# A change to a kernel

A Trainium2 kernel in Tile for eight cores. Each change is traced through the code before it is run; then its result is given, and at the end why.

## The inputs

From the reference program:

~~~python
kernel_name = 'mk_hybrid_d1_jaxref_r8_991441'
~~~

The reference program's inputs, by name, type and shape, before any split over the cores:

~~~text
L0_attn_a_x: bfloat16 [8, 512, 128]
L0_attn_a_Wq: bfloat16 [128, 128]
L0_attn_a_bq: bfloat16 [128]
L0_attn_a_Wk: bfloat16 [128, 128]
L0_attn_a_bk: bfloat16 [128]
L0_attn_a_Wv: bfloat16 [128, 128]
L0_attn_a_bv: bfloat16 [128]
L0_attn_a_Wo: bfloat16 [128, 128]
L0_attn_a_bo: bfloat16 [128]
L0_attn_b_head_mask: bfloat16 [16]
L0_attn_b_qkv_w: bfloat16 [384, 128]
L0_attn_b_qkv_b: bfloat16 [384]
L0_attn_b_fc_w: bfloat16 [128, 128]
L0_attn_b_fc_b: bfloat16 [128]
L0_ffn_router_scale: bfloat16 [128]
L0_ffn_router_w: bfloat16 [128, 8]
L0_ffn_gating_w: bfloat16 [8, 2, 256, 128]
L0_ffn_linear_w: bfloat16 [8, 256, 128]
L0_ffn_per_expert_scale: bfloat16 [8]
~~~

## The kernel

This version passes the check below. Lines that stand in the diff are not repeated here, as marked.

~~~python
import numpy as np
import ml_dtypes
from concourse import mybir
import concourse.bass as bass
BF = mybir.dt.bfloat16
F32 = mybir.dt.float32
FR = mybir.dt.float32r
H = mybir.dt.float16
I32 = mybir.dt.int32
U32 = mybir.dt.uint32
A = mybir.AluOpType
AF = mybir.ActivationFunctionType
AX = mybir.AxisListType
PSUM = bass.MemoryType.PSUM
ACT = mybir.EngineType.Activation
def input_shard_spec():
    return {"L0_attn_a_x": (("core_a", "core_b", "hbm"), None, None)}
def _bf(a):
    return np.ascontiguousarray(a.astype(ml_dtypes.bfloat16))
def _tables():
    p = np.arange(128)
    ident = np.eye(128)
    stk = (p[:, None] % 32 == p[None, :] % 32) * 1.0
    bmask = (p[:, None] // 32 == p[None, :] // 32) * 1.0
    gsel = np.zeros((128, 4, 16))
    for kt in range(4):
        gsel[p, kt, 4 * kt + p // 32] = 1.0
    rowm = (p[:, None] % 32 // 8 == np.arange(4)[None, :]) * 1.0
    iota = np.tile(np.arange(8.0), (128, 1))
    main = np.concatenate([ident, stk, bmask, gsel.reshape(128, 64), rowm, iota], axis=1)
    gselT = gsel.transpose(2, 1, 0).reshape(16, 512)
    sel8 = np.zeros((16, 8, 128))
    for e in range(8):
        sel8[e, e, :] = 1.0
    small = np.concatenate([gselT, sel8.reshape(16, 1024)], axis=1)
    return _bf(main), _bf(small)
def kernel(tc, ins, outs):
    nc = tc.nc
    out = outs[0]
    x = ins["L0_attn_a_x"]
    t_main, t_small = _tables()
    d_main = nc.inline_tensor(t_main, name="tab_main")
    d_small = nc.inline_tensor(t_small, name="tab_small")
    V, S_, PE, G = nc.vector, nc.scalar, nc.tensor, nc.gpsimd
    with nc.allow_low_precision("bf16 operands"), tc.tile_pool(name="cs", bufs=1) as cs, tc.tile_pool(
        name="sb", bufs=2
# ... lines 47 to 53 stand in the diff
        def misc(shape, dt, name):
            return pm.tile(shape, dt, name=name, tag="misc")
        cache = {}
        def T(name, shape, dt):
            if name not in cache:
                cache[name] = cs.tile(shape, dt, name=name)
            return cache[name]
        def bcast(ap, n):
# ... lines 62 to 67 stand in the diff
        nc.scalar.dma_start_transpose(out=wT[:, 0, :], in_=ins["L0_attn_a_Wq"][:, :])
        nc.scalar.dma_start_transpose(out=wT[:, 1, :], in_=ins["L0_attn_a_Wk"][:, :])
        tabm = cs.tile([128, t_main.shape[1]], BF, name="tabm")
        nc.gpsimd.dma_start(out=tabm[:], in_=d_main[:])
        bqc = cs.tile([128, 1], BF, name="bqc")
        nc.sync.dma_start(out=bqc[:], in_=ins["L0_attn_a_bq"].rearrange("(p o) -> p o", o=1))
        wo = cs.tile([128, 128], BF, name="wo")
        nc.sync.dma_start(out=wo[:], in_=ins["L0_attn_a_Wo"][:, :])
        S_.preload_act_table_set("natural_log_exp_and_others")
        nc.scalar.dma_start_transpose(out=wT[:, 2, :], in_=ins["L0_attn_a_Wv"][:, :])
        tabs = cs.tile([16, t_small.shape[1]], BF, name="tabs")
        nc.gpsimd.dma_start(out=tabs[:], in_=d_small[:])
        bvc = cs.tile([128, 1], BF, name="bvc")
        nc.sync.dma_start(out=bvc[:], in_=ins["L0_attn_a_bv"].rearrange("(p o) -> p o", o=1))
        rows = cs.tile([1, 1024], BF, name="rows")
        o_bo, o_qb, o_fb, o_hm, o_pe = 256, 384, 768, 896, 912
        def row_load(off, n):
# ... lines 85 to 101 stand in the diff
        row_load(o_fb, "attn_b_fc_b")
        row_load(o_hm, "attn_b_head_mask")
        qkvT = cs.tile([128, 384], BF, name="qkvT")
        nc.sync.dma_start_transpose(out=qkvT[:], in_=ins["L0_attn_b_qkv_w"][:, :])
        fcT = cs.tile([128, 128], BF, name="fcT")
        nc.sync.dma_start_transpose(out=fcT[:], in_=ins["L0_attn_b_fc_w"][:, :])
        ident = tabm[:, 0:128]
        stk = tabm[:, 128:256]
        bmask = tabm[:, 256:384]
        ones = cs.tile([1, 128], BF, name="ones")
        V.memset(ones[:], 1.0)
        mhalf = cs.tile([128, 4], F32, name="mhalf")
        V.memset(mhalf[:], -0.5)
        econst = cs.tile([128, 4], F32, name="econst")
        V.memset(econst[:], 2.718281828459045)
        id32 = cs.tile([128, 128], F32, name="id32")
        G.tensor_copy(out=id32[:], in_=ident)
        gself = cs.tile([128, 64], FR, name="gself")
        G.tensor_copy(out=gself[:], in_=tabm[:, 384:448])
        gsel = lambda kt: gself[:, 16 * kt : 16 * kt + 16]
        gselT = cs.tile([16, 512], FR, name="gselT")
        G.tensor_copy(out=gselT[:], in_=tabs[:, 0:512])
        idh = cs.tile([128, 128], H, name="idh")
        G.tensor_copy(out=idh[:], in_=ident)
        rowm = cs.tile([128, 4], F32, name="rowm")
        iota = cs.tile([128, 8], F32, name="iota")
        def ln_norm(xs, n, tag, want_rms=False, act=False):
            st = sb.tile([128, n, 6], F32, name="st", tag="st" + tag)
            mv = sb.tile([128, n, 2], F32, name="mv", tag="mv" + tag)
            ve = sb.tile([128, n], F32, name="ve", tag="ve" + tag)
            rs = sb.tile([128, n], F32, name="rs", tag="rs" + tag)
            xn = sb.tile([128, n, 128], F32, name="xn", tag="xn" + tag)
            for t in range(n):
                V.bn_stats(st[:, t, :], xs[:, t, :])
            for t in range(n):
                V.bn_aggr(mv[:, t, :], st[:, t, :])
            V.tensor_scalar(ve[:], mv[:, :, 1], 1e-5, None, A.add)
            if act:
                lv = sb.tile([128, n], F32, name="lv", tag="lv" + tag)
                S_.activation(lv[:], ve[:], AF.Ln)
                S_.activation(rs[:], lv[:], AF.Exp, scale=-0.5)
            else:
                G.tensor_tensor(rs[:], ve[:], mhalf[:, 0:n], A.pow)
            for t in range(n):
                V.tensor_scalar(xn[:, t, :], xs[:, t, :], mv[:, t, 0:1], rs[:, t : t + 1], A.subtract, A.mult)
            rms = None
            if want_rms:
                r2 = sb.tile([128, n], F32, name="r2", tag="r2" + tag)
                rms = sb.tile([128, n], F32, name="rms", tag="rms" + tag)
                V.tensor_tensor(r2[:], rs[:], rs[:], A.mult)
                V.tensor_tensor(r2[:], r2[:], mv[:, :, 1], A.mult)
                V.tensor_scalar(r2[:], r2[:], 1e-6, None, A.add)
                G.tensor_tensor(rms[:], r2[:], mhalf[:, 0:n], A.pow)
            return xn, rms
        def transposed(xn, n, ps):
# ... lines 157 to 169 stand in the diff
                PE.transpose(pt[:, 512 * h + 128 * t : 512 * h + 128 * t + 128], xn[:, 2 * h + t, :], id32[:])
        xTr = [cs.tile([128, 256], FR, name="xTr%d" % h) for h in range(2)]
# ... lines 172 to 177 stand in the diff
            PE.matmul(pg[:, 512 * h : 512 * h + 256], lhsT=AW[:], rhs=xTr[h][:], start=True, stop=True)
# ... lines 179 to 185 stand in the diff
                PE.matmul(ps[:, 256 * kt : 256 * kt + 256], lhsT=xTr[kt // 2][:, 128 * (kt % 2) : 128 * (kt % 2) + 128], rhs=gT[h][:], start=True, stop=True)
# ... lines 187 to 198 stand in the diff
            lnD = cs.tile([16, 256], F32, name="lnD%d" % h)
# ... lines 200 to 224 stand in the diff
        G.tensor_scalar(pes[:], bb[:, 128:136], 1.0 / 64.0, None, A.mult)
        rwf = cs.tile([128, 8], F32, name="rwf")
        rscf = cs.tile([128, 1], F32, name="rscf")
        G.tensor_copy(out=rscf[:], in_=rsc[:])
# ... lines 229 to 235 stand in the diff
            for kt in range(4):
                PE.matmul(ppf, lhsT=stk, rhs=W[:, kt, :], start=(kt == 0), stop=False)
            for i in range(2):
# ... lines 239 to 244 stand in the diff
                    PE.matmul(py[64 * i : 64 * i + 64, t, :], lhsT=PTm[:, i, t:128:2], rhs=vA[:, 2 * h + i, :], start=True, stop=True)
# ... lines 246 to 251 stand in the diff
            V.tensor_copy(out=xT[:], in_=pt[:])
            x32 = T("x32" + tag, [128, 256], F32)
            if x32_act is None:
                V.tensor_copy(out=x32[:], in_=pt[:])
            else:
                x32_act.append(lambda: S_.copy(x32[:], pt[:]))
            return xT, x32, rms
        def router(x32, rms, tag, late=False):
            pl = misc([128, 2, 8], F32, "pl")
            for t in range(2):
                PE.matmul(pl[:, t, :], lhsT=x32[:, 128 * t : 128 * t + 128], rhs=rwf[:], start=True, stop=True)
            l = pl
            m8 = sb.tile([128, 2, 8], F32, name="m8", tag="m8")
            i8 = sb.tile([128, 2, 8], U32, name="i8", tag="i8")
            for t in range(2):
                V.max(m8[:, t, :], l[:, t, :])
            d = sb.tile([128, 2], F32, name="d", tag="d")
            V.tensor_tensor(d[:], m8[:, :, 1], m8[:, :, 0], A.subtract)
            V.tensor_tensor(d[:], d[:], rms[:], A.mult)
            e2 = sb.tile([128, 2], F32, name="e2", tag="e2")
            G.tensor_tensor(e2[:], econst[:, 0:2], d[:], A.pow)
            for t in range(2):
                V.max_index(i8[:, t, :], m8[:, t, :], l[:, t, :])
            i8f = sb.tile([128, 2, 2], F32, name="i8f", tag="i8f")
            V.tensor_copy(out=i8f[:], in_=i8[:, :, 0:2])
            mk = sb.tile([128, 2, 2, 8], F32, name="mk", tag="mk")
            for k in range(2):
                V.tensor_tensor(mk[:, k], bcast(iota[:], 2), bcast_in(i8f[:, :, k], 8), A.is_equal)
                V.tensor_tensor(mk[:, k], mk[:, k], bcast(pes[:], 2), A.mult)
            r12 = sb.tile([128, 2, 2], F32, name="r12", tag="r12")
            V.tensor_scalar(r12[:, 1], e2[:], 1.0, None, A.add)
            V.reciprocal(r12[:, 0], r12[:, 1])
            V.tensor_tensor(r12[:, 1], r12[:, 0], e2[:], A.mult)
            for k in range(2):
                V.tensor_tensor(mk[:, k], mk[:, k], bcast_in(r12[:, k], 8), A.mult)
            cb = sb.tile([128, 2, 8], H, name="cb", tag="cb")
            V.tensor_tensor(cb[:], mk[:, 0], mk[:, 1], A.add)
            cl = sb.tile([128, 2, 4], F32, name="cl", tag="cl")
# ... lines 290 to 301 stand in the diff
                self.gs, self.xs, self.ps = {}, {}, {}
                self.n = 0
                self.stop = 31
            def gate0(self, pr):
                p0 = big("p0")
                for ee in range(2):
                    for hh in range(2):
                        PE.matmul(p0[:, 512 * ee + 256 * hh : 512 * ee + 256 * hh + 256], lhsT=gwT[:, 2 * pr + ee, 0, 128 * hh : 128 * hh + 128], rhs=self.xT[:], start=True, stop=True)
                g = ep.tile([128, 1024], H, name="g", tag="g", bufs=8)
                S_.activation(g[:], p0[:], AF.Gelu_apprx_tanh)
                self.gs[pr] = g
            def scale(self, q, cT, act):
                pcb = big("pcb")
                for ee in range(4):
                    e = 4 * q + ee
                    PE.matmul(pcb[:, 256 * ee : 256 * ee + 256], lhsT=tabs[0:8, 512 + 128 * e : 640 + 128 * e], rhs=cT[:], start=True, stop=True)
                x_ = ep.tile([128, 4, 256], H, name="xs", tag="xs", bufs=4)
                if act:
                    cs_ = ep.tile([128, 4, 256], H, name="cbs", tag="cbs", bufs=2)
                    S_.copy(cs_[:].rearrange("p a b -> p (a b)"), pcb[:])
                    V.tensor_tensor(x_[:], bcast(self.xT[:], 4), cs_[:], A.mult)
# ... lines 323 to 328 stand in the diff
                    e = 2 * pr + ee
                    rhs = self.xT[:] if late else self.xs[e // 4][:, e % 4, :]
                    for hh in range(2):
                        PE.matmul(p1[:, 512 * ee + 256 * hh : 512 * ee + 256 * hh + 256], lhsT=gwT[:, e, 1, 128 * hh : 128 * hh + 128], rhs=rhs, start=True, stop=True)
                if hold:
                    s = ep.tile([128, 1024], H, name="p1s", tag="p1s", bufs=4)
                    V.tensor_copy(out=s[:], in_=p1[:])
                    self.ps[pr] = s
                else:
                    self.ps[pr] = p1
            def late(self, pr):
                if pr == 0:
                    self.py = big("py")
                    self.stop = 15
                h = ep.tile([128, 1024], H, name="h", tag="h", bufs=4)
                V.scalar_tensor_tensor(h[:], self.ps[pr][:], 1.0 / 64.0, self.gs[pr][:], A.mult, A.mult)
                for ee in range(2):
                    for t in range(2):
                        o = 512 * t + 128 * (2 * pr + ee)
                        for hh in range(2):
                            PE.matmul(
                                self.py[:, o : o + 128],
                                lhsT=h[:, 512 * ee + 256 * hh + 128 * t : 512 * ee + 256 * hh + 128 * t + 128],
                                rhs=lw[:, 2 * pr + ee, hh, :],
                                start=(hh == 0),
                                stop=(hh == 1),
                            )
            def combine(self, xin, cl):
                r = sb.tile([128, 2, 128], F32, name="lc", tag="lc")
                for e in range(4):
                    for t in range(2):
                        o = 512 * t + 128 * e
                        V.scalar_tensor_tensor(r[:, t, :], self.py[:, o : o + 128], cl[:, t, e : e + 1], xin[:, t, :] if e == 0 else r[:, t, :], A.mult, A.add)
                return r
            def down(self, pr):
                if self.n == 0:
                    self.acc = pa.tile([128, 2, 128], F32, name="acc", tag="acc")
                h = ep.tile([128, 1024], H, name="h", tag="h", bufs=4)
                V.tensor_tensor(h[:], self.gs[pr][:], self.ps[pr][:], A.mult)
                for ee in range(2):
                    for hh in range(2):
                        for t in range(2):
                            PE.matmul(
                                self.acc[:, t, :],
                                lhsT=h[:, 512 * ee + 256 * hh + 128 * t : 512 * ee + 256 * hh + 128 * t + 128],
                                rhs=lw[:, 2 * pr + ee, hh, :],
                                start=(self.n == 0),
                                stop=(self.n == self.stop),
                                skip_group_check=True,
                            )
                            self.n += 1
            def finish(self, xin, xout):
                V.scalar_tensor_tensor(xout[:], self.acc[:], 64.0, xin[:], A.mult, A.add)
        x3 = [cs.tile([128, 2, 128], F32, name="x3_%d" % h) for h in range(2)]
        x3b = [cs.tile([128, 2, 128], F32, name="x3b_%d" % h) for h in range(2)]
        qT = [cs.tile([128, 256], H, name="qT%d" % h) for h in range(2)]
        km = [cs.tile([128, 4, 256], H, name="km%d" % h) for h in range(2)]
        vB = [cs.tile([128, 2, 16, 9], H, name="vB%d" % h) for h in range(2)]
        cols = cs.tile([128, 8], F32, name="cols")
        fcb = cs.tile([128, 128], F32, name="fcb")
        qkvv = cs.tile([128, 3, 128], BF, name="qkvv")
        def b_consts():
            for h in range(2):
                G.memset(vB[h][:], 1.0)
            G.tensor_copy(out=rowm[:], in_=tabm[:, 448:452])
            for c in range(3):
                G.tensor_copy(out=qkvv[:, c].rearrange("d (h r) -> d h r", r=8), in_=qkvT[:].rearrange("d (h c r) -> d c h r", c=3, r=8)[:, c])
            qbv = rows[:, o_qb : o_qb + 384].rearrange("o (h c r) -> o c h r", c=3, r=8)
            qbr = cs.tile([1, 4, 128], BF, name="qbr")
            for c in range(3):
                G.tensor_copy(out=qbr[:, c].rearrange("o (h r) -> o h r", r=8), in_=qbv[:, c])
            G.tensor_copy(out=qbr[:, 3].rearrange("o (h r) -> o h r", r=8), in_=bcast_in(rows[:, o_hm : o_hm + 16], 8))
            pc = misc([128, 512], F32, "pc")
            for c in range(4):
                PE.matmul(pc[:, 2 + c : 3 + c], lhsT=qbr[:, c, :], rhs=ones[:, 0:1], start=True, stop=True)
            PE.matmul(pc[:, 128:256], lhsT=ones[:], rhs=rows[:, o_fb : o_fb + 128], start=True, stop=True)
# ... lines 405 to 417 stand in the diff
            for t in range(2):
                PE.matmul(pq[:, 512 + 128 * t : 640 + 128 * t], lhsT=xT[:, 128 * t : 128 * t + 128], rhs=qkvv[:, 2], start=True, stop=True)
            V.tensor_scalar(qT[h][:], pq[:, 0:256], cols[:, 2:3], cols[:, 6:7], A.add, A.mult)
            kT = sb.tile([128, 256], H, name="kT", tag="kT")
            V.tensor_scalar(kT[:], pq[:, 256:512], cols[:, 3:4], cols[:, 5:6], A.add, A.mult)
            for i in range(4):
# ... lines 424 to 477 stand in the diff
            V.tensor_tensor(x4[hq][:], x3b[hq][:], pf[:], A.add)
        z = [cs.tile([128, 2, 128], BF, name="z%d" % h) for h in range(2)]
        every = [cs.tile([128, 8, 256], BF, name="every%d" % h) for h in range(2)]
        def gather(h):
            with tc.collective(replica_groups=[list(range(8))], shared_outs=[every[h][:]], sems=1) as cc:
                (recv,) = cc.sems
                cc.remote_dma_broadcast_einops(every[h][:], z[h][:].rearrange("p a b -> p (a b)"), remote_sem=recv, repeat="R p f -> S p R f")
                cc.wait_inc(recv, 16, acquire=[every[h][:]])
            for r in range(0, 8, 4):
# ... lines 487 to 576 stand in the diff
        gather(0)
        m1.gate0(1)
        m1.gate1(1, late=True)
        m1.late(0)
# ... lines 581 to 586 stand in the diff
            m1.gate1(pr)
            m1.down(pr)
        m1.finish(lc, z[1])
        gather(1)
~~~

## The check

Each version is built for the chip and then run in the instruction-level simulator with its race detector on. The run must end, and the outputs must be finite and agree with the reference within bounds. A version can fail by a data race, a semaphore race, a deadlock, NaN or inf, wrong values, a read of memory that it has not written, or a refusal by the build. The simulator fills memory that was never written with NaN and refuses most reads of bytes that still belong to an earlier tile. Tile gives a tile its slot at its first write; tiles of one tag take their slots in the order in which the code first writes them, while other ready work may be reordered; a deadlock over slots is found when the kernel is built.

## Change 1, to the kernel above

~~~diff
--- before.py
+++ after.py
@@ -47,7 +47,7 @@
     ) as sb, tc.tile_pool(name="ep", bufs=6) as ep, tc.tile_pool(name="pb", bufs=3, space=PSUM) as pb, tc.tile_pool(
         name="pa", bufs=1, space=PSUM
     ) as pa, tc.tile_pool(name="pm", bufs=1, space=PSUM) as pm, tc.manual_schedule(
-        engines={ACT, mybir.EngineType.SP}
+        engines={ACT, mybir.EngineType.SP, mybir.EngineType.PE}
     ):
         def big(name):
             return pb.tile([128, 1024], F32, name=name, tag="big")
@@ -62,6 +62,12 @@
             return ap.unsqueeze(1).to_broadcast([ap.shape[0], n, ap.shape[1]])
         def bcast_in(ap, n):
             return ap.unsqueeze(len(ap.shape)).to_broadcast(list(ap.shape) + [n])
+        zer = cs.tile([128, 512], BF, name="zer")
+        V.memset(zer[:], 0.0)
+        def warm(n, w=512):
+            p = big("wm")
+            for _ in range(n):
+                PE.matmul(p[:, 0:w], lhsT=zer[:, 0:128], rhs=zer[:, 0:w], start=True, stop=True)
         xa = cs.tile([128, 4, 128], BF, name="xa")
         nc.sync.dma_start(out=xa[:], in_=x[0].rearrange("(t p) d -> p t d", p=128))
         wT = cs.tile([128, 3, 128], BF, name="wT")
@@ -85,17 +91,17 @@
             src = ins["L0_" + n][:]
             nc.sync.dma_start(out=rows[:, off : off + src.shape[0]], in_=src.rearrange("(o n) -> o n", o=1))
         row_load(o_bo, "attn_a_bo")
+        row_load(o_pe, "ffn_per_expert_scale")
         xr = cs.tile([128, 2, 2, 128], BF, name="xr")
         nc.sync.dma_start(out=xr[:], in_=x[0].rearrange("(h p t) d -> p h t d", h=2, t=2))
+        rw0 = cs.tile([128, 8], BF, name="rw0")
+        nc.sync.dma_start(out=rw0[:], in_=ins["L0_ffn_router_w"][:, :])
+        rsc = cs.tile([128, 1], BF, name="rsc")
+        nc.sync.dma_start(out=rsc[:], in_=ins["L0_ffn_router_scale"].rearrange("(p o) -> p o", o=1))
         gwT = cs.tile([128, 8, 2, 256], BF, name="gwT")
         nc.sync.dma_start_transpose(
             out=gwT[:].rearrange("p e g h -> p (e g h)"), in_=ins["L0_ffn_gating_w"].rearrange("e g h d -> (e g h) d")
         )
-        row_load(o_pe, "ffn_per_expert_scale")
-        rw0 = cs.tile([128, 8], BF, name="rw0")
-        nc.sync.dma_start(out=rw0[:], in_=ins["L0_ffn_router_w"][:, :])
-        rsc = cs.tile([128, 1], BF, name="rsc")
-        nc.sync.dma_start(out=rsc[:], in_=ins["L0_ffn_router_scale"].rearrange("(p o) -> p o", o=1))
         lw = cs.tile([128, 8, 2, 128], BF, name="lw")
         nc.sync.dma_start(out=lw[:], in_=ins["L0_ffn_linear_w"].rearrange("e (k p) d -> p e k d", p=128))
         row_load(o_qb, "attn_b_qkv_b")
@@ -157,13 +163,15 @@
             for t in range(n):
                 PE.transpose(ps[:, 128 * t : 128 * t + 128], xn[:, t, :], id32[:])
         xn, _ = ln_norm(xa, 4, "a", act=True)
+        warm(14)
         pw = misc([128, 512], F32, "pw")
         PE.matmul(pw[:, 0:128], lhsT=wT[:, 0, :], rhs=wT[:, 1, :], start=True, stop=True)
         PE.matmul(pw[:, 256:257], lhsT=wT[:, 1, :], rhs=bqc[:], start=True, stop=True)
         AW = cs.tile([128, 128], FR, name="AW")
-        V.tensor_copy(out=AW[:], in_=pw[:, 0:128])
+        S_.copy(AW[:], pw[:, 0:128])
         u = cs.tile([128, 1], F32, name="u")
-        V.tensor_copy(out=u[:], in_=pw[:, 256:257])
+        S_.copy(u[:], pw[:, 256:257])
+        warm(4)
         pt = big("ptA")
         for h in range(2):
             for t in range(2):
@@ -172,6 +180,7 @@
         x32a = cs.tile([128, 2, 256], F32, name="x32a")
         V.tensor_copy(out=xTr[0][:], in_=pt[:, 0:256])
         S_.copy(xTr[1][:], pt[:, 512:768])
+        warm(1)
         gT = [cs.tile([128, 256], FR, name="gT%d" % h) for h in range(2)]
         pg = big("pg")
         for h in range(2):
@@ -179,7 +188,18 @@
         V.tensor_scalar(gT[0][:], pg[:, 0:256], u[:], None, A.add)
         S_.activation(gT[1][:], pg[:, 512:768], AF.Identity, bias=u[:])
         V.tensor_copy(out=x32a[:], in_=pt[:].rearrange("p (h c) -> p h c", h=2)[:, :, 0:256])
-        Es = []
+        pw2 = misc([128, 512], F32, "pw2")
+        bv16 = cs.tile([128, 1], BF, name="bv16")
+        G.tensor_scalar(bv16[:], bvc[:], 16.0, None, A.mult)
+        PE.matmul(pw2[:, 0:128], lhsT=wT[:, 2, :], rhs=wo[:], start=True, stop=True)
+        PE.matmul(pw2[:, 128:256], lhsT=bvc[:].to_broadcast([128, 128]), rhs=wo[:], start=True, stop=False)
+        PE.matmul(pw2[:, 128:256], lhsT=bv16[:].to_broadcast([128, 128]), rhs=wo[:], start=False, stop=False)
+        PE.matmul(pw2[:, 128:256], lhsT=ones[:], rhs=rows[:, o_bo : o_bo + 128], start=False, stop=True)
+        PE.matmul(pw2[:, 256:264], lhsT=ones[:], rhs=rows[:, o_pe : o_pe + 8], start=True, stop=True)
+        Wvo = cs.tile([128, 128], F32, name="Wvo")
+        bb = cs.tile([128, 136], F32, name="bb")
+        S_.copy(Wvo[:], pw2[:, 0:128])
+        Es, Ws = [], []
         for h in range(2):
             ps = big("psA")
             for kt in range(4):
@@ -187,12 +207,12 @@
             E = cs.tile([128, 4, 256], FR, name="EA%d" % h)
             S_.activation(E[:].rearrange("p a b -> p (a b)"), ps[:], AF.Exp, scale=float(128.0 ** -0.5))
             Es.append(E)
-        PE.matmul(pw[:, 128:256], lhsT=wT[:, 2, :], rhs=wo[:], start=True, stop=True)
-        Wvo = cs.tile([128, 128], F32, name="Wvo")
-        S_.copy(Wvo[:], pw[:, 128:256])
-        vA = cs.tile([128, 4, 128], F32, name="vA")
-        Ws = []
-        for h in range(2):
+        V.tensor_copy(out=bb[:], in_=pw2[:, 128:264])
+        pv = big("pv")
+        def pv_mm(ts):
+            for t in ts:
+                PE.matmul(pv[:, 128 * t : 128 * t + 128], lhsT=x32a[:, t // 2, 128 * (t % 2) : 128 * (t % 2) + 128], rhs=Wvo[:], start=True, stop=True)
+        def denom(h):
             pd = misc([16, 256], F32, "pd")
             for kt in range(4):
                 PE.matmul(pd[:], lhsT=gsel(kt), rhs=Es[h][:, kt, :], start=(kt == 0), stop=(kt == 3))
@@ -200,25 +220,23 @@
             S_.activation(lnD[:], pd[:], AF.Ln)
             R = cs.tile([16, 256], FR, name="R%d" % h)
             S_.activation(R[:], lnD[:], AF.Exp, scale=-1.0)
+            return R
+        def weights(h, R):
             pr = big("prA")
             for kt in range(4):
                 PE.matmul(pr[:, 256 * kt : 256 * kt + 256], lhsT=gselT[:, 128 * kt : 128 * kt + 128], rhs=R[:], start=True, stop=True)
             W = cs.tile([128, 4, 256], H, name="WA%d" % h)
             V.tensor_tensor(W[:].rearrange("p a b -> p (a b)"), Es[h][:].rearrange("p a b -> p (a b)"), pr[:], A.mult)
             Ws.append(W)
-        pv = big("pv")
-        for t in range(4):
-            PE.matmul(pv[:, 128 * t : 128 * t + 128], lhsT=x32a[:, t // 2, 128 * (t % 2) : 128 * (t % 2) + 128], rhs=Wvo[:], start=True, stop=True)
+        vA = cs.tile([128, 4, 128], F32, name="vA")
+        pv_mm((0,))
+        R0 = denom(0)
+        pv_mm((1, 2))
+        R1 = denom(1)
+        weights(0, R0)
+        pv_mm((3,))
         S_.copy(vA[:].rearrange("p a b -> p (a b)"), pv[:, 0:512])
-        pbias = misc([128, 512], F32, "pbias")
-        bv16 = cs.tile([128, 1], BF, name="bv16")
-        G.tensor_scalar(bv16[:], bvc[:], 16.0, None, A.mult)
-        PE.matmul(pbias[:, 0:128], lhsT=bvc[:].to_broadcast([128, 128]), rhs=wo[:], start=True, stop=False)
-        PE.matmul(pbias[:, 0:128], lhsT=bv16[:].to_broadcast([128, 128]), rhs=wo[:], start=False, stop=False)
-        PE.matmul(pbias[:, 0:128], lhsT=ones[:], rhs=rows[:, o_bo : o_bo + 128], start=False, stop=True)
-        PE.matmul(pbias[:, 128:136], lhsT=ones[:], rhs=rows[:, o_pe : o_pe + 8], start=True, stop=True)
-        bb = cs.tile([128, 136], F32, name="bb")
-        S_.copy(bb[:], pbias[:, 0:136])
+        weights(1, R1)
         xrb = cs.tile([128, 2, 2, 128], F32, name="xrb")
         G.tensor_tensor(xrb[:].rearrange("p h t d -> p (h t) d"), xr[:].rearrange("p h t d -> p (h t) d"), bcast(bb[:, 0:128], 4), A.add)
         pes = cs.tile([128, 8], F32, name="pes")
@@ -229,7 +247,7 @@
         G.tensor_scalar(rwf[:], rw0[:], rscf[:], float(128.0 ** -0.5), A.mult, A.mult)
         G.tensor_copy(out=iota[:], in_=tabm[:, 452:460])
         x2 = [cs.tile([128, 2, 128], F32, name="x2_%d" % h) for h in range(2)]
-        def a_out(h):
+        def a_pool(h):
             W = Ws[h]
             pp = pa.tile([128, 2, 128], F32, name="pp", tag="acc")
             ppf = pp[:].rearrange("p a b -> p (a b)")
@@ -239,6 +257,8 @@
                 PE.matmul(pp[:, i, :], lhsT=ident, rhs=W[:, 2 * h + i, 128 * i : 128 * i + 128], start=False, stop=(i == 1))
             PTm = T("PTm%d" % h, [128, 2, 128], F32)
             V.tensor_tensor(PTm[:], pp[:], bcast(bmask, 2), A.mult)
+            return PTm
+        def a_out(h, PTm):
             py = misc([128, 2, 128], F32, "py")
             for t in range(2):
                 for i in range(2):
@@ -246,6 +266,8 @@
             V.tensor_tensor(x2[h][:], xrb[:, h], py[:], A.add)
         def ffn_ln(xin, tag, act=False, x32_act=None):
             xn, rms = ln_norm(xin, 2, tag, True, act)
+            return lambda: ffn_tr(xn, rms, tag, x32_act)
+        def ffn_tr(xn, rms, tag, x32_act):
             pt = misc([128, 256], F32, "ptf")
             transposed(xn, 2, pt)
             xT = T("xT" + tag, [128, 256], H)
@@ -290,12 +312,14 @@
             if late:
                 V.tensor_tensor(cl[:], mk[:, 0, :, 0:4], mk[:, 1, :, 0:4], A.add)
                 V.tensor_scalar(cl[:], cl[:], 4096.0, None, A.mult)
+            return cl, lambda: router_t(cb, tag)
+        def router_t(cb, tag):
             pct = misc([8, 256], H, "pct")
             for t in range(2):
                 PE.transpose(pct[:, 128 * t : 128 * t + 128], cb[:, t, :], idh[:])
             cT = T("cT" + tag, [8, 256], H)
             V.tensor_copy(out=cT[:], in_=pct[:])
-            return cT, cl
+            return cT
         class Main:
             def __init__(self, xT, tag):
                 self.xT, self.tag = xT, tag
@@ -323,6 +347,16 @@
                 else:
                     V.tensor_tensor(x_[:], bcast(self.xT[:], 4), pcb[:].rearrange("p (a b) -> p a b", a=4), A.mult)
                 self.xs[q] = x_
+            def scale_m(self, q, cT):
+                pcb = misc([128, 512], F32, "pcbm")
+                for ee in range(2):
+                    e = 2 * q + ee
+                    PE.matmul(pcb[:, 256 * ee : 256 * ee + 256], lhsT=tabs[0:8, 512 + 128 * e : 640 + 128 * e], rhs=cT[:], start=True, stop=True)
+                if q % 2 == 0:
+                    self.xs[q // 2] = ep.tile([128, 4, 256], H, name="xs", tag="xs", bufs=4)
+                x_ = self.xs[q // 2]
+                o = 2 * (q % 2)
+                V.tensor_tensor(x_[:, o : o + 2, :], bcast(self.xT[:], 2), pcb[:].rearrange("p (a b) -> p a b", a=2), A.mult)
             def gate1(self, pr, hold=False, late=False):
                 p1 = big("p1")
                 for ee in range(2):
@@ -405,13 +439,17 @@
             V.tensor_copy(out=cols[:, 2:6], in_=pc[:, 2:6])
             V.tensor_copy(out=fcb[:], in_=pc[:, 128:256])
             G.tensor_scalar(cols[:, 6:7], cols[:, 5:6], float(8.0 ** -0.5), None, A.mult)
-        def qkv_half(h):
+        def qkv_ln(h):
             xn, _ = ln_norm(x3[h], 2, "q")
             G.tensor_tensor(x3b[h][:], x3[h][:], bcast(fcb[:], 2), A.add)
+            return xn
+        def qkv_tr(h, xn):
             pt = misc([128, 256], F32, "ptq")
             transposed(xn, 2, pt)
             xT = T("xTq%d" % h, [128, 256], H)
             V.tensor_copy(out=xT[:], in_=pt[:])
+            return xT
+        def qkv_mm(h, xT):
             pq = big("pq")
             PE.matmul(pq[:, 0:256], lhsT=qkvv[:, 0], rhs=xT[:], start=True, stop=True)
             PE.matmul(pq[:, 256:512], lhsT=qkvv[:, 1], rhs=xT[:], start=True, stop=True)
@@ -424,54 +462,61 @@
                 V.tensor_scalar(km[h][:, i, :], kT[:], rowm[:, i : i + 1], None, A.mult)
             V.tensor_copy(out=vB[h][:, :, :, 0:8], in_=pq[:, 512:768].rearrange("p (t h r) -> p t h r", t=2, r=8))
         x4 = [cs.tile([128, 2, 128], F32, name="x4_%d" % h) for h in range(2)]
-        def b_half(hq, res):
-            av = pa.tile([128, 2, 16, 9], F32, name="av", tag="acc")
-            first = True
-            for kt in range(4):
-                kh, kk = kt // 2, kt % 2
-                for gp in range(2):
-                    for ip in range(2):
-                        ps = big("psB")
-                        for i in range(2):
-                            for g in range(2):
-                                gg = 2 * gp + g
-                                PE.matmul(
-                                    ps[:, 512 * g + 256 * i : 512 * g + 256 * i + 256],
-                                    lhsT=km[kh][32 * gg : 32 * gg + 32, 2 * ip + i, 128 * kk : 128 * kk + 128],
-                                    rhs=qT[hq][32 * gg : 32 * gg + 32, :],
-                                    start=True,
-                                    stop=True,
-                                )
-                        E = ep.tile([128, 2, 2, 256], BF, name="EB", tag="EB")
-                        S_.activation(E[:].rearrange("p a b c -> p (a b c)"), ps[:], AF.Exp)
-                        for g in range(2):
-                            for i in range(2):
-                                hd = 4 * (2 * gp + g) + 2 * ip + i
-                                for qt in range(2):
-                                    last = kt == 3 and gp == 1 and ip == 1 and g == 1 and i == 1 and qt == 1
-                                    PE.matmul(
-                                        av[:, qt, hd, :],
-                                        lhsT=E[:, g, i, 128 * qt : 128 * qt + 128],
-                                        rhs=vB[kh][:, kk, hd, :],
-                                        start=first,
-                                        stop=last,
-                                        skip_group_check=True,
-                                    )
-                                    first = False
-                        yield
+        units = [(hq, kt, gp, ip) for hq in range(2) for kt in range(4) for gp in range(2) for ip in range(2)]
+        EB, AVT = {}, {}
+        def b_s(u):
+            hq, kt, gp, ip = units[u]
+            kh, kk = kt // 2, kt % 2
+            ps = big("psB")
+            for i in range(2):
+                for g in range(2):
+                    gg = 2 * gp + g
+                    PE.matmul(
+                        ps[:, 512 * g + 256 * i : 512 * g + 256 * i + 256],
+                        lhsT=km[kh][32 * gg : 32 * gg + 32, 2 * ip + i, 128 * kk : 128 * kk + 128],
+                        rhs=qT[hq][32 * gg : 32 * gg + 32, :],
+                        start=True,
+                        stop=True,
+                    )
+            E = ep.tile([128, 2, 2, 256], BF, name="EB", tag="EB", bufs=6)
+            S_.activation(E[:].rearrange("p a b c -> p (a b c)"), ps[:], AF.Exp)
+            EB[u] = E
+        def b_av(u):
+            hq, kt, gp, ip = units[u]
+            kh, kk = kt // 2, kt % 2
+            if u % 16 == 0:
+                AVT[hq] = pa.tile([128, 2, 16, 9], F32, name="av", tag="acc")
+            av = AVT[hq]
+            n = 0
+            for g in range(2):
+                for i in range(2):
+                    hd = 4 * (2 * gp + g) + 2 * ip + i
+                    for qt in range(2):
+                        PE.matmul(
+                            av[:, qt, hd, :],
+                            lhsT=EB[u][:, g, i, 128 * qt : 128 * qt + 128],
+                            rhs=vB[kh][:, kk, hd, :],
+                            start=(u % 16 == 0 and n == 0),
+                            stop=(u % 16 == 15 and n == 7),
+                            skip_group_check=True,
+                        )
+                        n += 1
+        def b_norm(hq):
+            av = AVT[hq]
             rec = sb.tile([128, 2, 16], F32, name="rec", tag="rec")
             V.reciprocal(rec[:], av[:, :, :, 8])
             on = sb.tile([128, 2, 16, 8], H, name="on", tag="on")
             for qt in range(2):
                 V.tensor_tensor(on[:, qt], av[:, qt, :, 0:8], bcast_in(rec[:, qt, :], 8), A.mult)
-            res.append(on)
-            yield
+            return on
         def b_out(hq, on):
             pot = misc([128, 256], H, "pot")
             for qt in range(2):
                 PE.transpose(pot[:, 128 * qt : 128 * qt + 128], on[:, qt].rearrange("p h r -> p (h r)"), idh[:])
             oT = sb.tile([128, 256], H, name="oT", tag="oT")
             V.tensor_scalar(oT[:], pot[:], cols[:, 4:5], cols[:, 5:6], A.add, A.mult)
+            return oT
+        def b_fc(hq, oT):
             pf = misc([128, 2, 128], F32, "pf")
             for qt in range(2):
                 PE.matmul(pf[:, qt, :], lhsT=oT[:, 128 * qt : 128 * qt + 128], rhs=fcT[:], start=True, stop=True)
@@ -487,90 +532,114 @@
                 nc.sync.dma_start(
                     out=out[r : r + 4].rearrange("r (h p t) d -> h p r (t d)", h=2, t=2)[h], in_=every[h][:, r : r + 4, :]
                 )
-        def steps(g, n):
-            for _ in range(n):
-                next(g)
-        a_out(0)
         act_q = []
+        P0 = a_pool(0)
+        P1 = a_pool(1)
+        a_out(0, P0)
         f0 = ffn_ln(x2[0], "f0", act=True, x32_act=act_q)
+        a_out(1, P1)
+        f1 = ffn_ln(x2[1], "f1", x32_act=act_q)
         S_.preload_act_table_set("gelu_apprx_tanh_and_others")
+        warm(6)
+        xTf0, x32f0, rms0 = f0()
         act_q.pop()()
-        m0 = Main(f0[0], "f0")
+        warm(3)
+        m0 = Main(xTf0, "f0")
         m0.gate0(0)
-        c0, cl0 = router(f0[1], f0[2], "f0", late=True)
-        a_out(1)
+        cl0, rt0 = router(x32f0, rms0, "f0", late=True)
         m0.gate1(0, late=True)
         m0.gate0(1)
-        f1 = ffn_ln(x2[1], "f1", x32_act=act_q)
         m0.gate1(1, late=True)
+        xTf1, x32f1, rms1 = f1()
         m0.gate0(2)
+        act_q.pop()()
         m0.late(0)
-        act_q.pop()()
+        _, rt1 = router(x32f1, rms1, "f1")
         m0.gate0(3)
+        c0 = rt0()
         m0.late(1)
         m0.scale(1, c0, True)
-        c1, _ = router(f1[1], f1[2], "f1")
+        m1 = Main(xTf1, "f1")
+        m1.gate0(0)
+        c1 = rt1()
         lc = m0.combine(x2[0], cl0)
-        m1 = Main(f1[0], "f1")
-        m1.gate0(0)
-        for pr in range(2, 4):
-            m0.gate1(pr)
-            m0.down(pr)
+        m0.gate1(2)
+        m1.gate0(1)
+        m0.gate1(3)
+        m0.down(2)
+        m1.scale(0, c1, True)
+        m0.down(3)
         m0.finish(lc, x3[0])
-        m1.scale(0, c1, True)
+        xq0 = qkv_ln(0)
         b_consts()
-        m1.gate0(1)
-        qkv_half(0)
+        m1.gate0(2)
         m1.gate1(0)
         m1.scale(1, c1, True)
-        m1.gate0(2)
+        m1.gate1(1)
         m1.down(0)
-        m1.gate1(1)
         m1.gate0(3)
+        S_.preload_act_table_set("exp_and_others")
+        xTq0 = qkv_tr(0, xq0)
         m1.down(1)
-        S_.preload_act_table_set("exp_and_others")
-        r0, r1 = [], []
-        b0 = b_half(0, r0)
-        b1 = b_half(1, r1)
+        qkv_mm(0, xTq0)
         m1.gate1(2)
+        m1.gate1(3)
         m1.down(2)
-        m1.gate1(3)
         m1.down(3)
         m1.finish(x2[1], x3[1])
-        steps(b0, 2)
-        qkv_half(1)
-        steps(b0, 15)
-        steps(b1, 1)
-        b_out(0, r0[0])
-        steps(b1, 2)
-        g0 = ffn_ln(x4[0], "g0")
-        steps(b1, 3)
-        c0, _ = router(g0[1], g0[2], "g0")
-        m0 = Main(g0[0], "g0")
-        steps(b1, 6)
-        m0.scale(0, c0, False)
-        steps(b1, 1)
-        m0.scale(1, c0, False)
-        steps(b1, 1)
-        m0.gate1(0, hold=True)
-        steps(b1, 3)
-        b_out(1, r1[0])
-        S_.preload_act_table_set("gelu_apprx_tanh_and_others")
-        g1 = ffn_ln(x4[1], "g1", x32_act=act_q)
-        m0.gate0(0)
-        m0.gate1(1, hold=True)
+        xq1 = qkv_ln(1)
+        st = {}
+        def fill(u):
+            if u == 1:
+                st["xq"] = qkv_tr(1, xq1)
+            elif u == 2:
+                qkv_mm(1, st["xq"])
+            elif u == 15:
+                st["on"] = b_norm(0)
+            elif u == 16:
+                st["oT"] = b_out(0, st["on"])
+            elif u == 17:
+                b_fc(0, st["oT"])
+                st["f"] = ffn_ln(x4[0], "g0")
+            elif u == 20:
+                st["g0"] = st["f"]()
+            elif u == 21:
+                _, st["rt"] = router(st["g0"][1], st["g0"][2], "g0")
+            elif u == 25:
+                st["c0"] = st["rt"]()
+                st["m0"] = Main(st["g0"][0], "g0")
+            elif u in (26, 27, 28, 29):
+                st["m0"].scale_m(u - 26, st["c0"])
+        b_s(0)
+        b_s(1)
+        for u in range(32):
+            if u + 2 < 32:
+                b_s(u + 2)
+            if u == 31:
+                S_.preload_act_table_set("gelu_apprx_tanh_and_others")
+                m0 = st["m0"]
+                m0.gate0(0)
+                m0.gate1(0)
+            b_av(u)
+            fill(u)
+        on1 = b_norm(1)
         m0.gate0(1)
-        m0.gate1(2, hold=True)
+        oT1 = b_out(1, on1)
+        m0.gate1(1)
+        b_fc(1, oT1)
+        f1 = ffn_ln(x4[1], "g1", x32_act=act_q)
+        m0.gate0(2)
         m0.down(0)
-        m0.gate0(2)
-        m0.gate1(3, hold=True)
+        m0.gate1(2)
         m0.down(1)
         m0.gate0(3)
+        xTg1, x32g1, rms1 = f1()
         act_q.pop()()
+        m0.gate1(3)
         m0.down(2)
-        m1 = Main(g1[0], "g1")
+        m1 = Main(xTg1, "g1")
         m1.gate0(0)
-        c1, cl1 = router(g1[1], g1[2], "g1", late=True)
+        cl1, rt1 = router(x32g1, rms1, "g1", late=True)
         m1.gate1(0, late=True)
         m0.down(3)
         m0.finish(x4[0], z[0])
@@ -581,6 +650,7 @@
         m1.gate0(2)
         m1.late(1)
         m1.gate0(3)
+        c1 = rt1()
         m1.scale(1, c1, False)
         lc = m1.combine(x4[1], cl1)
         for pr in range(2, 4):
~~~

### Trace

**Step 1. The hunks in order.**
- `engines={ACT, ...SP, ...PE}`: PE joins the manually scheduled engines.
- `zer` [128,512] BF and `warm`: adds unread "wm" tiles of tag "big" (3 slots, 2 banks each).
- Loads: `row_load(o_pe, ...)`, `rw0` and `rsc` move ahead of the `gwT` transpose on the sync queue.
- Start of attention A: `warm(14)`, `warm(4)`, `warm(1)`; `AW` and `u` are copied by `S_`.
- New `pw2` (tag misc, 1 slot) takes over Wvo, the bias sums and the expert-scale broadcast; `bb` comes from columns 128:264.
- `denom`, `weights` and `pv_mm` split the old loop.
- `a_pool`/`a_out`, `ffn_ln`/`ffn_tr` and `router`/`router_t` are splits that return lambdas or tiles.
- `scale_m`: misc PSUM, half of an `xs` tile per call.
- `qkv_half` becomes `qkv_ln`, `qkv_tr` and `qkv_mm`.
- `b_half` becomes `b_s`, `b_av` and `b_norm` over 32 units; `b_out` is split into `b_out` and `b_fc`.
- The main sequence is rewritten; at the tail, `c1 = rt1()` is added before `m1.scale(1, c1, False)`.

**Step 2. `warm`.** Is `zer` written first? `V.memset(zer[:], 0.0)` precedes every call. One matmul writes 512 fp32, one bank, which the Trainium skill's PSUM page allows. Nothing reads "wm", so its slot frees after its last matmul.

**Step 3. `pw2` operands and shapes.** The reads are `wT[:, 2]`, `wo`, `bvc`, `bv16`, `ones`, `rows[o_bo]` and `rows[o_pe]`. The DMAs, the memset of `ones` and `G.tensor_scalar(bv16[:], bvc[:], ...)` all stand earlier. Columns 128:264 are 136 wide, and `bb` is [128,136]: the bias is in 0:128 and the scale in 128:136, as `pes` reads it. Could the `start=True` on 256:264 spoil the accumulation in 128:256? A start clears bits, not data, and that group has already had `stop=True`. Values hold.

**Step 4. "big" slots in attention A with PE in order.** The order is wm, wm, ptA, wm, pg, psA0, psA1, pv, prA0, prA1. psA0 follows the third wm. ptA is released by the V copy `x32a` and pg by `gT`, neither needing later PE work. pv stays live until `S_.copy(vA...)`, which needs `pv_mm((3,))`. Before that, PE issues `weights(0, R0)`, needing one slot for prA0 beside pv; the psA slots free after their Exps. ACT order is Exp, Exp, Ln, Exp, Ln, Exp, copy vA: no cycle. The misc order pw, pw2, pd, pd likewise waits only on readers that precede.

**Step 5. "acc", one slot.** `a_pool(1)` waits for the `PTm0` multiply, which is V work depending only on `a_pool(0)`. Later: m0.acc is read by `finish`, m1.acc by `finish`, av0 by `b_norm(0)` at u = 15, before `b_av(16)` first writes av1. `b_norm(1)` comes before the first `m0.down(0)`. Each reader stands ahead of the next writer.

**Step 6. FFN of block A, "big".** After the wm tiles: p0(0), p1(0), p0(1), p1(1), p0(2), py, p0(3). At p0(2) the live ones are p1(0), p1(1) and p0(1), the last freed by its Gelu. py is first written after `V.scalar_tensor_tensor(h...)` has read p1(0), so a slot exists. `f1()` puts "ptf" in misc; its ACT reader, popped after `m0.gate0(2)`, precedes the `pl` of `router(x32f1, ...)` on PE, and on ACT follows only Gelu 2. `rt0()` transposes `cb` of router f0; with 2 buffers, the second router's `cb` does not displace it. Nothing blocks.

**Step 7. The order around `b_consts()`.** The new lines are:
`m0.finish(lc, x3[0])`
`xq0 = qkv_ln(0)`
`b_consts()`
What does `qkv_ln` read? After `ln_norm(x3[h], 2, "q")` it issues `G.tensor_tensor(x3b[h][:], x3[h][:], bcast(fcb[:], 2), A.add)`. Who writes `fcb`? It is made by `fcb = cs.tile([128, 128], F32, name="fcb")`, which writes nothing. The write is `V.tensor_copy(out=fcb[:], in_=pc[:, 128:256])`, inside `b_consts()`, fed by the `ones` x `rows[o_fb]` matmul into `pc`. `b_consts` is called once, now after `qkv_ln(0)`.

In the removed sequence, `b_consts()` came first, then `m1.gate0(1)`, then `qkv_half(0)`, which held the same add. The split pulled the add in front.

Could an ordering still put the copy first? Dependencies follow program order: the read of `fcb` is traced before its only write, so the later copy is a write after that read and must wait for it. No schedule lets h = 0 read the loaded bias. At the read the tile has had no first write, and so not even a slot of its own.

**Step 8. How far it spreads.** `x3b[0]` feeds `V.tensor_tensor(x4[hq][:], x3b[hq][:], pf[:], A.add)` in `b_fc(0, ...)`, and from there half 0 of the output. `qkv_ln(1)` comes after `b_consts()` and is sound. In `qkv_mm(0)`, `cols`, `qkvv` and `vB` are used after `b_consts()`, so those hold.

**Step 9. The unit pipeline.** At u = 0, `b_s(0)`, `b_s(1)` and `b_s(2)` are issued, then `b_av(0)`. The units u < 8 have kt = 0 or 1, so kh = 0. kt = 2 starts at u = 8, with `b_s(8)` issued in trip 6; `qkv_mm(1)` is filled at u = 2, so `km[1]` is ready. `qT[1]` is first read by `b_s(16)` in trip 14. EB has 6 slots and at most 3 are unread. At u = 31, `gate0(0)` and `gate1(0)` take big slots while the psB tiles are released by their Exps; `xs[0]` comes from `scale_m` at trips 26 and 27. That part is consistent.

**Step 10. `scale_m`.** q = 0..3 covers experts 2q and 2q+1; offset 2*(q%2) fills halves of `xs[0]` and `xs[1]`. The 512 fp32 of misc are one bank. The indices agree with `self.xs[e // 4][:, e % 4, :]`.

**Step 11. Weighing.** One fault stands: the GpSimd add in `qkv_ln(0)` reads `fcb` before its only write, on every schedule. The PSUM slot orders traced by hand show no cycle. The forecast is a refused or NaN-bearing read of memory never written, met at that add; a NaN in the output would be only its consequence.

Verdict before the run: it reads memory that it has not written, or goes out of bounds (chance of passing: 3 in 100).

### Result

The version read memory that it had not written, or went out of bounds.

~~~text
concourse.bass_interp.WorkerFailure: Worker process crashed during simulation: 1 (exit code 1), 2 (exit code 1), 3 (exit code 1), 4 (exit code 1), 5 (exit code 1), 6 (exit code 1), 7 (exit code 1), 8 (exit code 1)
Worker 1 raised RuntimeError: Attempt to read data for sbuf tensor fcb_324 (id: 73) accessed memory that's uninitialized
(The other workers' errors are in this exception's `raised`, and on stderr.)
~~~

## Trying a fix

Step 7 found this fault: the message's sbuf tensor `fcb_324` is the tile `fcb`, read uninitialized by the `x3b` add in `qkv_ln(0)`. A repair can place `b_consts()`, its only writer, ahead of that call. Swapping the two lines keeps every split of the change.

~~~diff
--- before.py
+++ after.py
@@ -571,6 +571,6 @@
         m0.down(3)
         m0.finish(lc, x3[0])
+        b_consts()
         xq0 = qkv_ln(0)
-        b_consts()
         m1.gate0(2)
         m1.gate1(0)
~~~

The copy into `fcb` now precedes both adds in program order, so each add waits for it. `qkv_ln` issues no PE or ACT work in its default mode, so the manual orders and the misc slot order stay as they were, and the build already accepted those. The remaining risk is a fault in the rewritten second half that the crash hid, such as wrong values or a race; steps 9 and 10 speak against one. Chance of passing: 88 in 100.

The patched version passed the check.

The run confirms that with `b_consts()` traced before `qkv_ln(0)` the whole check passes; the patched version was not run on a chip. The patch cures the fault: the add now reads the copied bias. It gives up the chance to start half 0's `x3b` add before the `fcb` copy, which was never valid. Moving that add alone behind `b_consts()` would also have served. No run tested the change's other hunks alone.

## Why change 1 failed

The rule comes from the code and the message: most reads of an sbuf tile, this add's among them, must follow, in program order, a write of the same bytes of that tile. Tile orders accesses as they are traced, so a copy traced later becomes a write after the read.

Before the change, `b_consts()` stood ahead of `qkv_half(0)`, which held the same add.

A chip would be harmed too, by the code (not run): `x3b[0]` would get whatever bytes lay there in place of the bias.

The trace in hindsight. The forecast was right, by the real cause; step 7 decided it. Step 5 says the `PTm0` multiply is work "depending only on `a_pool(0)`": it also reads `bmask`, a slice of the DMA-loaded `tabm`. Step 6 says the ACT copy "follows only Gelu 2": Gelu 0 and 1, among others, precede it as well. Step 7 says "The new lines are" and lists three: `xq0 = qkv_ln(0)` alone is new, the other two are context. Step 11 left open a refusal or a NaN-bearing read; the message settles a refusal. The slot orders of steps 4 to 6 are consistent with the patched version, which built and ran to its end.

To carry over. When a helper is split and one part is called earlier, list each tile that part reads and confirm that the write which fills it is still traced before it.
